# A change to a kernel

A Trainium2 kernel in raw Bass. Each change is traced through the code before it is run; then its result is given, and at the end why.

## The inputs

From the reference program:

~~~python
kernel_name = 'mk_metaformer_d1_conv_nhwc256_r4_10b186'
~~~

The reference program's inputs, by name, type and shape:

~~~text
x: float32 [32, 16, 16, 64]
L0_conv_w_q: float32 [1, 1, 64, 256]
L0_conv_w_k: float32 [1, 1, 64, 256]
L0_conv_w_v: float32 [1, 1, 64, 256]
L0_conv_w_local: float32 [3, 3, 256, 256]
L0_conv_b_local: float32 [256]
L0_conv_w_out: float32 [1, 1, 256, 64]
L0_conv_b_out: float32 [64]
L0_ffn_Wg: float32 [64, 8]
L0_ffn_bg: float32 [8]
L0_ffn_W1: float32 [8, 64, 256]
L0_ffn_b1: float32 [8, 256]
L0_ffn_W2: float32 [8, 256, 64]
L0_ffn_b2: float32 [8, 64]
~~~

## The kernel

This version passes the check below. Parts that the changes do not touch are left out, as marked.

~~~python
import numpy as np
import concourse.bass as bass
from concourse import mybir
from contextlib import ExitStack
F32 = mybir.dt.float32
F16 = mybir.dt.float16
U32 = mybir.dt.uint32
ACT = mybir.ActivationFunctionType
ALU = mybir.AluOpType
AX = mybir.AxisListType
B, HI, WI, C = 32, 16, 16, 64
HEADS, DK, WSZ = 8, 32, 8
HC = HEADS * DK
E, HID = 8, 256
P = 128
WT = WSZ * WSZ
NT = B * HI * WI // P
TG = 4
NG = NT // TG
GT = TG * P
IG = GT // (HI * WI)
PAIRS = HEADS // 2
EP = E // 2
TAPS = 9
PADW = WI + 2
CH = E * HID // P
EPS_C, EPS_T = 1e-6, 1e-5
SCALE = DK ** -0.5
XS = 16.0
WS = 16.0
def at(g, per, extra):
    i, off = g
    static = off * per + extra
    return static if i is None else i * (2 * per) + static
def sh(g, d):
# ... lines 36 to 43 stand in the diff
    return at(g, per, extra)
def wait(eng, sem, value):
    if isinstance(value, int) and value <= 0:
        return
    eng.wait_ge(sem, value)
def steps(eng, body, first, last):
    for s in range(first, 4):
        body((None, s))
    with eng.Fori(2, NG // 2 - 1) as i:
        body((i, 0))
        body((i, 1))
    for s in range(NG - 2, last + 1):
# ... lines 56 to 61 stand in the diff
    with ctx:
        def sb(name, shape, dt=F32):
            return ctx.enter_context(nc.sbuf_tensor(name, shape, dt))
        def sem(name):
            return ctx.enter_context(nc.semaphore(name))
        ident = sb("ident", [P, P])
        ident16 = sb("ident16", [P, P], F16)
        iota8 = sb("iota8", [P, E])
        sel = sb("sel", [2 * E, EP, P], F16)
# ... lines 71 to 76 left out
        wvT = sb("wvT", [P, 2, 2, C])
        wloc = sb("wloc", [P, 2, TAPS, HC])
        wo_sb = sb("wo_sb", [P, 2, C])
        wo_h = sb("wo_h", [DK, HEADS, C])
        vlT = sb("vlT", [P, TAPS, 2, P])
        rows = sb("rows", [23, P])
        cols = sb("cols", [P, 23])
        ybias = sb("ybias", [P, 1])
        bg_sb = sb("bg_sb", [P, E])
# ... lines 86 to 88 left out
        cv32 = sb("cv32", [P, TAPS * C])
        cv = sb("cv", [P, TAPS, 2, C], F16)
        wvo = sb("wvo", [P, PAIRS, C])
        w1_sb = sb("w1_sb", [P, E * HID])
        w1_hi = sb("w1_hi", [P, E * HID], F16)
        w1_lo = sb("w1_lo", [P, E * HID], F16)
        wg_sb = sb("wg_sb", [P, E])
        wg_hl = sb("wg_hl", [P, 2, E], F16)
        w2_sb = sb("w2_sb", [P, E, 2, C])
        x_sb = sb("x_sb", [P, NT, C])
        x1 = sb("x1", [P, NT, C])
        st = sb("st", [P, NT, 6])
        mean = sb("mean", [P, NT])
        rstd = sb("rstd", [P, NT])
        va = sb("va", [P, NT])
        vb = sb("vb", [P, NT])
        vc = sb("vc", [P, NT])
        xn = sb("xn", [P, 2, TG, 2, C])
        hl = sb("hl", [P, 2, TG, 2, C], F16)
        xsp = sb("xsp", [P, 2, IG, PADW, PADW], F16)
        bd = sb("bd", [P, 2, TG * 2, 2, WT])
        bt = sb("bt", [P, 2, TG * 2, P])
# ... lines 111 to 118 left out
        zs = sb("zs", [P, 2, TG, PAIRS, P])
        ys = sb("ys", [P, 2, GT])
        tmp = sb("tmp", [P, 2, TG, C])
        xs2 = sb("xs2", [P, 2, GT], F16)
        lg = sb("lg", [P, 2, TG, E])
# ... lines 124 to 129 left out
        oh = sb("oh", [P, 2, 2, TG, E])
        wd = sb("wd", [P, 2, TG, E])
        wdh = sb("wdh", [P, 2, TG, 2, E], F16)
        wdT = sb("wdT", [2 * E, 2, GT], F16)
        wb = zs[:].rearrange("p b t a c -> p b t (a c)")
        wl = wloc[:].rearrange("p k t o -> p k (t o)")
# ... lines 136 to 139 left out
        banks = [ctx.enter_context(nc.psum_tensor(f"bank{i}", [P, 512], F32)) for i in range(8)]
        wts = sem("wts")
        wts2 = sem("wts2")
        wlocs = sem("wlocs")
        ffnw = sem("ffnw")
        xl = [sem(f"xl{i}") for i in range(4)]
# ... lines 146 to 151 stand in the diff
        w1_ready = sem("w1_ready")
        sq_in = sem("sq_in")
        sq_done = sem("sq_done")
        zeroed = sem("zeroed")
        norm_ready = sem("norm_ready")
        x16_done = sem("x16_done")
        xt32_done = sem("xt32_done")
        xsp_ready = sem("xsp_ready")
        bd_ready = sem("bd_ready")
        a_done = sem("a_done")
        a_ready = sem("a_ready")
        bt_done = sem("bt_done")
        bt_ready = sem("bt_ready")
# ... lines 165 to 173 left out
        z_done = sem("z_done")
        z_ready = sem("z_ready")
        conv_done = sem("conv_done")
        att_done = sem("att_done")
        y_ready = sem("y_ready")
        yt_done = sem("yt_done")
        x1_ready = sem("x1_ready")
        half_ready = sem("half_ready")
        st_ready = sem("st_ready")
# ... lines 183 to 199 left out
        stored = [sem(f"stored{i}") for i in range(2)]
        block = ctx.enter_context(nc.Block())
        x_tiles = x.rearrange("(t p) d -> p t d", p=P)
# ... lines 203 to 211 stand in the diff
        def _(sp):
            QT = NT // 4
            sp.dma_start(wq_sb[:], w_q[0, 0]).then_inc(wts, 16)
            sp.dma_start(wk_sb[:], w_k[0, 0]).then_inc(wts, 16)
# ... lines 216 to 223 stand in the diff
                    b = prv[1] % 2
                    wait(sp, out_ready, at(prv, 1, 1))
                    sp.dma_start(out_tiles[:, bass.ds(idx(prv, TG), TG), :], ob[:, b]).then_inc(stored[b], 16)
            steps(sp, body, 0, NG)
            for b in range(2):
                sp.wait_ge(stored[b], 16 * (NG // 2))
        @block.gpsimd
        def _(pool):
            nc.gpsimd.memset(ident[:], 0.0).then_inc(pself, 1)
            nc.gpsimd.iota(iota8[:], [[1, E]], base=0, channel_multiplier=0,
                           allow_small_or_imprecise_dtypes=True).then_inc(idn, 1)
            pool.wait_ge(pself, 1)
            nc.gpsimd.affine_select(out=ident[:], in_=ident[:], compare_op=ALU.not_equal, fill=1.0, base=0,
                                    pattern=[[-1, P]], channel_multiplier=1).then_inc(idn, 1)
            pool.wait_ge(idn, 2)
# ... lines 239 to 247 stand in the diff
                        continue
                    wait(pool, rs_ready, at(t, TG, v + 1))
                    wait(pool, pt_done, at(t, TG, v - 1))
                    nc.gpsimd.tensor_tensor(pn[:, v % 2, :].rearrange("p (h j) -> p h j", h=HEADS), pe_[:, v % 2],
                                            rs[:, v % 2].unsqueeze(2).broadcast_to([P, HEADS, WT]),
                                            ALU.mult).then_inc(pn_ready, 1)
            steps(pool, body, 0, NG - 1)
            def experts(g):
# ... lines 256 to 260 left out
                nc.gpsimd.tensor_tensor(acc[:, b], yw[:, 0], yw[:, 1], ALU.add).then_inc(acc_ready, 1)
                for p in (2, 3):
                    wait(pool, yw_ready, at(g, EP, p + 1))
                    wait(pool, acc_ready, at(g, 3, p - 1))
                    nc.gpsimd.tensor_tensor(acc[:, b], acc[:, b], yw[:, p], ALU.add).then_inc(acc_ready, 1)
            steps(pool, experts, 0, NG - 1)
        @block.scalar
        def _(act):
            act.dma_start(wo_sb[:], w_out[0, 0].rearrange("(k i) o -> i k o", i=P)).then_inc(wts2, 16)
            act.dma_start(wo_h[:], w_out[0, 0].rearrange("(h d) o -> d h o", d=DK)).then_inc(wts2, 16)
            act.dma_start(rows[0:16, :], b1.rearrange("e (k n) -> (e k) n", n=P)).then_inc(wts2, 16)
            act.dma_start(rows[16:20, :], b2.rearrange("(p e) n -> p (e n)", e=2)).then_inc(wts2, 16)
            act.dma_start(rows[20:22, :], b_local.rearrange("(k n) -> k n", n=P)).then_inc(wts2, 16)
            act.dma_start(rows[22:23, 0:C], b_out.unsqueeze(0)).then_inc(wts2, 16)
# ... lines 275 to 312 stand in the diff
                    t, v = tile(g, u)
                    if real(t):
                        wait(act, sub_ready, at(t, TG, v + 1))
                        wait(act, pn_ready, at(t, TG, v - 1))
                        wait(act, sum_ready, at(t, TG, v - 1))
                        nc.scalar.activation(pe_[:, v % 2], sc[:, v % 2], ACT.Exp,
                                             scale=SCALE / XS / XS).then_inc(exp_ready, 1)
                    t, v = tile(g, u - 2)
                    if real(t):
                        wait(act, pt_done, at(t, TG, v + 1))
                        wait(act, z_done, at(t, TG, v - 1))
                        nc.scalar.copy(pt[:, v % 2], ptb[:].rearrange("p (a b) -> p a b", a=PAIRS)).then_inc(pt_ready, 1)
                    t, v = tile(g, u - 3)
                    if real(t):
                        wait(act, z_done, at(t, TG, v + 1))
                        wait(act, att_done, at(t, 1, -1))
                        nc.scalar.copy(zs[:, t[1] % 2, v], zb[:].rearrange("p (a b) -> p a b", a=PAIRS)).then_inc(z_ready, 1)
                    prv = sh(g, -1)
# ... lines 331 to 341 stand in the diff
                    if real(g):
                        for c in (2 * j, 2 * j + 1):
                            e, k = expert(c)
                            wait(act, h_done, at(g, CH, c + 1))
                            wait(act, ffn2_done, at(g, CH // 2, (c - 4) // 2 + 1))
                            nc.scalar.activation(hh[:, c % 4], hidb[c % 4][:], ACT.Gelu, scale=1.0 / (XS * WS),
                                                 bias=cols[:, 2 * e + k:2 * e + k + 1]).then_inc(gelu_ready, 1)
                    if j == 3 and real(nxt):
                        wait(act, gate_step, at(nxt, GATE, 7))
                        nc.scalar.activation(th[:, nxt[1] % 2], gap[:, nxt[1] % 2], ACT.Tanh, scale=0.5).then_inc(tanh_ready, 1)
                    if j == 5 and real(nxt):
                        wait(act, wt_done, at(nxt, 1, 1))
                        wait(act, wb_done, at(nxt, EP, -EP))
                        nc.scalar.copy(wdT[:, nxt[1] % 2], half(ring[1])[0:2 * E]).then_inc(wt_ready, 1)
                    if j in (6, 7) and real(nxt):
                        for p in (2 * (j - 6), 2 * (j - 6) + 1):
                            wait(act, wb_done, at(nxt, EP, p + 1))
                            wait(act, yw_ready, at(nxt, EP, -EP))
                            nc.scalar.copy(wb[:, nxt[1] % 2, p], ring[p % 2][:]).then_inc(wb_ready, 1)
            steps(act, experts, -1, NG - 1)
        @block.vector
        def _(dve):
            n = [0]
            def link(ins):
# ... lines 366 to 387 stand in the diff
            nc.vector.tensor_copy(wvT[:], banks[3][:, 0:2 * C].rearrange("p (k c) -> p k c", k=2)
                                  .unsqueeze(2).broadcast_to([P, 2, 2, C])).then_inc(prep_cp, 1)
            nc.vector.tensor_copy(cols[:], banks[3][:, 256:256 + 23]).then_inc(prep_cp, 1)
            dve.wait_ge(idn, 3)
            link(nc.vector.tensor_tensor(
                sel[:].rearrange("k p (e c) -> k (p e) c", e=2),
                ident[0:2 * E, 0:E].unsqueeze(2).broadcast_to([2 * E, E, C]),
                ident[0:2 * E, E:2 * E].unsqueeze(2).broadcast_to([2 * E, E, C]), ALU.add))
            dve.wait_ge(prep_pe, 2)
            link(nc.vector.tensor_scalar(g32[:], banks[4][:], WS, None, ALU.mult))
            link(nc.vector.tensor_copy(g_hi[:], g32[:]))
            link(nc.vector.tensor_tensor(g_lo[:], g32[:], g_hi[:], ALU.subtract))
            link(nc.vector.tensor_scalar(wvo[:], banks[5][:, 0:PAIRS * C].rearrange("p (a c) -> p a c", a=PAIRS),
# ... lines 401 to 425 stand in the diff
                    o = xn[:, b, v] if dup else xn[:, b, v, 0]
                    i = src[:, idx(g, TG, v), :]
                    if dup:
                        i = i.unsqueeze(1).broadcast_to([P, 2, C])
                    ins = nc.vector.tensor_scalar(o, i, mean[:, bass.ds(idx(g, TG, v), 1)],
                                                  rstd[:, bass.ds(idx(g, TG, v), 1)], ALU.subtract, ALU.mult)
                ins.then_inc(half_ready, 1)
                wait(dve, half_ready, at(g, 2, hb + 1))
                nc.vector.tensor_copy(hl[:, b, :, 0, :], xn[:, b, :, 0, :]).then_inc(half_ready, 1)
                wait(dve, half_ready, at(g, 2, hb + 2))
                nc.vector.tensor_tensor(hl[:, b, :, 1, :], xn[:, b, :, 0, :], hl[:, b, :, 0, :],
# ... lines 437 to 442 stand in the diff
                        src = dots[v % 2][:].rearrange("p (h j) -> p h j", h=HEADS)
                        wait(dve, dots_done, at(t, TG, v + 1))
                        nc.vector.tensor_reduce(mx[:, v % 2], src, axis=AX.X, op=ALU.max).then_inc(mx_ready, 1)
                        wait(dve, mx_ready, at(t, TG, v + 1))
                        wait(dve, exp_ready, at(t, TG, v - 1))
                        nc.vector.tensor_tensor(sc[:, v % 2], src, mx[:, v % 2].unsqueeze(2).broadcast_to([P, HEADS, WT]),
                                                ALU.subtract).then_inc(sub_ready, 1)
                    t, v = tile(g, u - 1)
                    if real(t):
                        wait(dve, exp_ready, at(t, TG, v + 1))
                        nc.vector.reduce_sum(sm[:, v % 2], pe_[:, v % 2], axis=AX.X).then_inc(sum_ready, 1)
# ... lines 454 to 471 stand in the diff
                        xd = x1[:, bass.ds(idx(prv2, TG), TG), :]
                        nc.vector.tensor_tensor(tmp[:, b], src[:, :, 0], xs, ALU.add).then_inc(x1_ready, 1)
                        wait(dve, x1_ready, at(prv2, 2, 1))
                        nc.vector.tensor_tensor(xd, src[:, :, 1], tmp[:, b], ALU.add).then_inc(x1_ready, 1)
                        wait(dve, x1_ready, at(prv2, 2, 2))
# ... lines 477 to 497 stand in the diff
                    wait(dve, acc_ready, at(t, 3, (-2, -2, -1, 0)[p]))
                    nc.vector.scalar_tensor_tensor(yw[:, p], outb[p % 2][:], cols[:, 16 + p:17 + p], wb[:, t[1] % 2, p],
                                                   ALU.add, ALU.mult).then_inc(yw_ready, 1)
                halves = ring[0][:].rearrange("p (t k c) -> p t k c", t=TG, k=2)
                def residual_high():
                    wait(dve, f_done, at(prv, 1, 1))
                    nc.vector.tensor_tensor(tmp[:, prv[1] % 2], halves[:, :, 0], x1[:, bass.ds(idx(prv, TG), TG), :],
                                            ALU.add).then_inc(o_step, 1)
                def gate():
# ... lines 507 to 513 left out
                    gl = ring[1][:, 0:TG * 2 * E].rearrange("p (t k e) -> p t k e", t=TG, k=2)
                    wait(dve, gate_done, at(nxt, 1, 1))
                    step(nc.vector.scalar_tensor_tensor(lg[:, b], gl[:, :, 0], 1.0 / (XS * WS),
                                                        bg_sb[:].unsqueeze(1).broadcast_to([P, TG, E]), ALU.mult, ALU.add))
                    after()
                    step(nc.vector.scalar_tensor_tensor(lg[:, b], gl[:, :, 1], 1.0 / (XS * WS), lg[:, b], ALU.mult, ALU.add))
                    after()
                    if real(prv):
# ... lines 522 to 525 left out
                    step(nc.vector.tensor_tensor(gap[:, b], top[:, b, :, 1], top[:, b, :, 0], ALU.subtract))
# ... lines 527 to 549 left out
                for j in range(CH // 2):
                    if j == 0:
                        if real(prv):
                            pair_out(prv, 3)
                        if real(nxt):
                            wait(dve, xt2_done, at(nxt, 1, 1))
                            wait(dve, h_done, at(nxt, CH, -CH))
                            nc.vector.tensor_copy(xs2[:, nxt[1] % 2], half(ring[0])).then_inc(xs2_ready, 1)
                    if j in (2, 4, 6) and real(g):
                        pair_out(g, j // 2 - 1)
                    if j == 3:
                        if real(nxt):
                            gate()
                        elif real(prv):
                            residual_high()
                        if real(prv):
                            b = prv[1] % 2
                            wait(dve, stored[b], at(sh(prv, -b), 8, 0))
                            wait(dve, o_step, at(prv, 1, 1))
                            nc.vector.tensor_tensor(ob[:, b], halves[:, :, 1], tmp[:, b], ALU.add).then_inc(out_ready, 1)
                    if j == 7 and real(nn):
                        wait(dve, xt2_done, at(nn, 1, -1))
                        normalise(nn, x1, False, NT + 2 * NG)
            steps(dve, experts, -2, NG)
        @block.tensor
        def _(pe):
# ... lines 576 to 578 left out
            for bank, w in ((banks[0], wq_sb), (banks[1], wk_sb), (banks[2], wv_sb)):
                for h in range(HEADS):
                    nc.tensor.transpose(bank[0:DK, h * C:(h + 1) * C], w[:, h * DK:(h + 1) * DK], ident[0:C, 0:C])
            for k in range(2):
                nc.tensor.transpose(banks[3][:, k * C:(k + 1) * C], wv_sb[:, k * P:(k + 1) * P], ident[0:C, 0:C])
            nc.tensor.transpose(banks[3][:, 256:256 + 23], rows[:], ident[0:23, 0:23]).then_inc(prep_pe, 1)
            pe.wait_ge(prep_cp, 5)
            for h in range(HEADS):
                nc.tensor.matmul(banks[4][:, h * C:(h + 1) * C], wqT[:, h].rearrange("p a c -> p (a c)"), wkT[:, h],
                                 start=True, stop=True)
            for h in range(HEADS):
                o = (h % 2) * C
                nc.tensor.matmul(banks[5][o:o + C, (h // 2) * C:(h // 2 + 1) * C], wvTh[:, h], wo_h[:, h],
                                 start=True, stop=True)
# ... lines 593 to 624 stand in the diff
                        b = t[1] % 2
                        if v == 0:
                            wait(pe, a_ready, at(t, PAIRS, PAIRS))
                            wait(pe, bd_ready, at(t, 2, 2))
                        wait(pe, sub_ready, at(t, TG, v - 1))
                        for pr in range(PAIRS):
                            for w in range(2):
                                last = nc.tensor.matmul(
                                    dots[v % 2][w * WT:(w + 1) * WT, pr * P:(pr + 1) * P],
# ... lines 634 to 699 stand in the diff
                    if real(t):
                        wait(pe, pn_ready, at(t, TG, v + 1))
                        wait(pe, pt_ready, at(t, TG, v))
                        for pr in range(PAIRS):
                            last = nc.tensor.transpose(ptb[:, pr * P:(pr + 1) * P], pn[:, v % 2, pr * P:(pr + 1) * P], ident[:])
                        last.then_inc(pt_done, 1)
                    t, v = tile(g, u - 3)
                    if real(t):
                        wait(pe, pt_ready, at(t, TG, v + 1))
                        wait(pe, bt_ready, at(t, 2, 2))
                        wait(pe, z_ready, at(t, TG, v))
                        zo = zb[:].rearrange("p (a y n c) -> p a y n c", a=PAIRS, y=WSZ, n=2)
                        for w in range(2):
                            last = nc.tensor.matmul(zo[:, :, :, w, :], bt[:, t[1] % 2, 2 * v + w],
                                                    pt[:, v % 2, :, w * WT:(w + 1) * WT], start=True, stop=True)
# ... lines 715 to 720 stand in the diff
                    for c in (2 * j, 2 * j + 1):
                        e, k = expert(c)
                        hf = (e % 2) * C
# ... lines 724 to 726 left out
                        last = nc.tensor.matmul(outb[(c // 4) % 2][hf:hf + C, :], w2_sb[:, e, k], hh[:, c % 4],
                                                start=(k == 0), stop=(k == 1))
                    last.then_inc(ffn2_done, 1)
                for j in range(CH // 2):
                    if real(g):
                        for c in (2 * j, 2 * j + 1):
# ... lines 733 to 737 left out
                            nc.tensor.matmul(hidb[c % 4][:], w1_hi[:, o:o + P], xs2[:, g[1] % 2], start=True, stop=False)
                            nc.tensor.matmul(hidb[c % 4][:], w1_lo[:, o:o + P], xs2[:, g[1] % 2], start=False,
                                             stop=True).then_inc(h_done, 1)
                    if j == 0 and real(prv):
                        ffn2(prv, CH // 2 - 1)
                    if j > 0 and real(g):
                        ffn2(g, j - 1)
                    if j == 0 and real(nxt):
                        wait(pe, norm_ready, at(nxt, 1, NG + 1))
                        wait(pe, wb_ready, at(nxt, EP, -1))
                        for k in range(TG):
                            last = nc.tensor.transpose(half(ring[0])[:, k * P:(k + 1) * P],
                                                       hl[:, nxt[1] % 2, k].rearrange("p a c -> p (a c)"), ident16[:])
                        last.then_inc(xt2_done, 1)
                    if j == 1 and real(nxt):
                        wait(pe, xs2_ready, at(nxt, 1, 1))
                        wait(pe, wb_ready, at(nxt, EP, 0))
                        for v in range(TG):
                            last = nc.tensor.matmul(ring[1][:, v * 2 * E:(v + 1) * 2 * E], xs2[:, nxt[1] % 2, v * P:(v + 1) * P],
                                                    wg_hl[:].rearrange("p k e -> p (k e)"), start=True, stop=True)
                        last.then_inc(gate_done, 1)
                    if j == 3 and real(prv):
                        wait(pe, acc_ready, at(prv, 3, 3))
                        if not real(nxt):
                            wait(pe, out_ready, at(prv, 1, 0))
                            wait(pe, wb_ready, EP * NG)
                        for k in range(TG):
                            last = nc.tensor.transpose(ring[0][:, k * P:(k + 1) * P], acc[:, prv[1] % 2, k * P:(k + 1) * P], ident[:])
                        last.then_inc(f_done, 1)
                    if j == 5 and real(nxt):
                        wait(pe, gate_step, at(nxt, GATE, GATE))
                        for k in range(TG):
                            last = nc.tensor.transpose(half(ring[1])[0:2 * E, k * P:(k + 1) * P],
                                                       wdh[:, nxt[1] % 2, k].rearrange("p a e -> p (a e)"), ident16[:])
                        last.then_inc(wt_done, 1)
                    if j in (6, 7) and real(nxt):
                        for p in (2 * (j - 6), 2 * (j - 6) + 1):
                            wait(pe, wt_ready, at(nxt, 1, 1))
                            if p == 0:
                                wait(pe, out_ready, at(prv, 1, 1))
# ... lines 778 to 798 left out
~~~

## The check

Each version is built for the chip and then run in the instruction-level simulator with its race detector on. The run must end, and the outputs must be finite and agree with the reference within bounds. A version can fail by a data race, a semaphore race, a deadlock, NaN or inf, wrong values, a read of memory that it has not written, or a refusal by the build. The simulator fills memory that was never written with NaN and refuses most reads of bytes that still belong to an earlier tile.

## Change 1, to the kernel above

~~~diff
--- before.py
+++ after.py
@@ -36,8 +36,8 @@
     return (g[0], g[1] + d)
 def real(g):
     return g[0] is not None or 0 <= g[1] < NG
-def is_first(g):
-    return g[0] is None and g[1] == 0
+def is_step(g, s):
+    return g[0] is None and g[1] == s
 def tile(g, u):
     return sh(g, u // TG), u % TG
 def idx(g, per, extra=0):
@@ -56,6 +56,7 @@
         body((None, s))
 def expert(c):
     return 2 * (c // 4) + c % 2, (c % 4) // 2
+N2 = NT - 4 * TG
 GATE = 21
 def program(nc, x, w_q, w_k, w_v, w_local, b_local, w_out, b_out, wg, bg, w1, b1, w2, b2, out):
     ctx = ExitStack()
@@ -146,6 +147,7 @@
         idn = sem("idn")
         prep_pe = sem("prep_pe")
         prep_cp = sem("prep_cp")
+        vl_ready = sem("vl_ready")
         dself = sem("dself")
         pself = sem("pself")
         aself = sem("aself")
@@ -203,9 +205,13 @@
         out_tiles = out.rearrange("(t p) d -> p t d", p=P)
         dots = [banks[0], banks[1]]
         ptb, zb = banks[2], banks[3]
+        attb = banks[4]
+        BTA, BTB, X16, XT32, A0, A1, YT, A2, A3 = range(9)
+        turn = [banks[5 + k % 3] for k in range(9)]
+        a_turn = (A0, A1, A2, A3)
+        hidb = [banks[i] for i in range(4)]
         outb = [banks[4], banks[5]]
         ring = [banks[6], banks[7]]
-        hidb = [banks[i] for i in range(4)]
         def half(bank):
             return bank[:, 0:256].bitcast(F16)
         @block.sync
@@ -216,8 +222,13 @@
             sp.dma_start(wv_sb[:], w_v[0, 0]).then_inc(wts, 16)
             for q in range(4):
                 sp.dma_start(x_sb[:, q * QT:(q + 1) * QT, :], x_tiles[:, q * QT:(q + 1) * QT, :]).then_inc(xl[q], 16)
-            for k in range(2):
-                sp.dma_start(wloc[:, k], w_local.rearrange("a b i o -> i (a b) o")[k * P:(k + 1) * P]).then_inc(wlocs, 16)
+                if q == 0:
+                    for k in range(2):
+                        sp.dma_start(wloc[:, k], w_local.rearrange("a b i o -> i (a b) o")[k * P:(k + 1) * P]).then_inc(wlocs, 16)
+            for h in range(2):
+                sp.dma_start(w1_sb[h * C:(h + 1) * C, :].rearrange("c (e n) -> c e n", e=E),
+                             w1.rearrange("e c n -> c e n")).then_inc(ffnw, 16)
+            sp.dma_start(w2_sb[:], w2.rearrange("e (k n) c -> n e k c", n=P)).then_inc(ffnw, 16)
             def body(g):
                 prv = sh(g, -1)
                 if real(prv):
@@ -239,9 +250,10 @@
             nc.gpsimd.tensor_copy(ident16[:], ident[:]).then_inc(idn, 1)
             nc.gpsimd.memset(xsp[:], 0.0).then_inc(zeroed, 1)
             nc.gpsimd.memset(bd[:], 0.0).then_inc(zeroed, 1)
-            pool.wait_ge(w1_ready, 2)
-            nc.gpsimd.tensor_tensor(w1_lo[:], w1_sb[:], w1_hi[:], ALU.subtract).then_inc(w1_ready, 1)
             def body(g):
+                if is_step(g, 2):
+                    pool.wait_ge(w1_ready, 2)
+                    nc.gpsimd.tensor_tensor(w1_lo[:], w1_sb[:], w1_hi[:], ALU.subtract).then_inc(w1_ready, 1)
                 for u in range(TG):
                     t, v = tile(g, u)
                     if not real(t):
@@ -275,38 +287,48 @@
             act.dma_start(rows[22:23, C:P], b_out.unsqueeze(0)).then_inc(wts2, 16)
             act.dma_start(bg_sb[:], bg.unsqueeze(0).broadcast_to([P, E])).then_inc(ffnw, 16)
             for h in range(2):
-                act.dma_start(w1_sb[h * C:(h + 1) * C, :].rearrange("c (e n) -> c e n", e=E),
-                              w1.rearrange("e c n -> c e n")).then_inc(ffnw, 16)
                 act.dma_start(wg_sb[h * C:(h + 1) * C, :], wg).then_inc(ffnw, 16)
-            act.dma_start(w2_sb[:], w2.rearrange("e (k n) c -> n e k c", n=P)).then_inc(ffnw, 16)
             act.wait_ge(prep_pe, 1)
             nc.scalar.copy(wkT[:], banks[1][0:DK, :].rearrange("p (h c) -> p h c", h=HEADS)).then_inc(prep_cp, 1)
             nc.scalar.copy(wvTh[:], banks[2][0:DK, :].rearrange("p (h c) -> p h c", h=HEADS)).then_inc(prep_cp, 1)
-            act.wait_ge(ffnw, 16 * 6)
-            nc.scalar.mul(w1_sb[:], w1_sb[:], WS).then_inc(w1_ready, 1)
-            act.wait_ge(w1_ready, 1)
-            nc.scalar.copy(w1_hi[:], w1_sb[:]).then_inc(w1_ready, 1)
             act.wait_ge(sq_in, 1)
-            nc.scalar.sqrt(vb[:], va[:]).then_inc(sq_done, 1)
+            nc.scalar.sqrt(vb[:, 0:NT // 4], va[:, 0:NT // 4]).then_inc(sq_done, 1)
             def body(g):
                 nxt = sh(g, 1)
+                if is_step(g, 0):
+                    for k in range(TAPS):
+                        act.wait_ge(prep_pe, 3 + k)
+                        nc.scalar.copy(vlT[:, k], banks[2 + k % 2][:, 0:2 * P].rearrange("p (a b) -> p a b", a=2)).then_inc(vl_ready, 1)
+                        if k == 4:
+                            act.wait_ge(sq_in, 2)
+                            nc.scalar.sqrt(vb[:, NT // 4:], va[:, NT // 4:]).then_inc(sq_done, 1)
+                    act.wait_ge(prep_pe, 3 + TAPS)
+                    nc.scalar.mul(cv32[:, 0:8 * C], banks[4][:], WS).then_inc(vl_ready, 1)
+                    nc.scalar.mul(cv32[:, 8 * C:], banks[1][:, 0:C], WS).then_inc(vl_ready, 1)
+                if is_step(g, 2):
+                    act.wait_ge(ffnw, 16 * 6)
+                    nc.scalar.mul(w1_sb[:], w1_sb[:], WS).then_inc(w1_ready, 1)
+                    act.wait_ge(w1_ready, 1)
+                    nc.scalar.copy(w1_hi[:], w1_sb[:]).then_inc(w1_ready, 1)
+                if is_step(g, NG - 1):
+                    act.wait_ge(sq_in, 3)
+                    nc.scalar.sqrt(vb[:, 0:N2], va[:, 0:N2]).then_inc(sq_done, 1)
                 for u in range(TG):
                     if real(nxt):
-                        if u == 0:
+                        if u == 1:
                             wait(act, x16_done, at(nxt, 1, 1))
                             wait(act, conv_done, at(nxt, 1, -1))
-                            if is_first(nxt):
+                            if is_step(nxt, 0):
                                 act.wait_ge(zeroed, 1)
                             b = nxt[1] % 2
-                            src = half(ring[nxt[1] % 2])
+                            src = half(turn[X16])
                             nc.scalar.copy(xsp[:, b, :, 1:1 + HI, 1:1 + WI],
                                            src.rearrange("p (m y c) -> p m y c", m=IG, y=HI)).then_inc(xsp_ready, 1)
-                        if u in (1, 2):
-                            for pr in (2 * (u - 1), 2 * (u - 1) + 1):
+                        if u in (2, 3):
+                            for pr in (2 * (u - 2), 2 * (u - 2) + 1):
                                 wait(act, a_done, at(nxt, PAIRS, pr + 1))
                                 wait(act, dots_done, at(nxt, TG, -TG))
-                                k = (2, 3, 5, 6)[pr]
-                                src = ring[(k + nxt[1]) % 2]
+                                src = turn[a_turn[pr]]
                                 dst = aa[:, nxt[1] % 2, pr, :].rearrange("p (n ty c) -> p ty n c", n=2, c=WSZ)
                                 nc.scalar.mul(dst, src[:].rearrange("p (ty n c) -> p ty n c", n=2, c=WSZ),
                                               1.0 / WS).then_inc(a_ready, 1)
@@ -331,11 +353,10 @@
                     if u == TG - 1 and real(prv):
                         wait(act, att_done, at(prv, 1, 1))
                         wait(act, yt_done, at(prv, 1, -1))
-                        src = outb[prv[1] % 2]
-                        nc.scalar.activation(ys[:, prv[1] % 2, :], src[:], ACT.Identity, scale=1.0 / (XS * WS), bias=ybias[:, 0:1]).then_inc(y_ready, 1)
+                        nc.scalar.activation(ys[:, prv[1] % 2, :], attb[:], ACT.Identity, scale=1.0 / (XS * WS), bias=ybias[:, 0:1]).then_inc(y_ready, 1)
             steps(act, body, -1, NG)
-            act.wait_ge(sq_in, 2)
-            nc.scalar.sqrt(vb[:], va[:]).then_inc(sq_done, 1)
+            act.wait_ge(sq_in, 4)
+            nc.scalar.sqrt(vb[:, N2:], va[:, N2:]).then_inc(sq_done, 1)
             def experts(g):
                 nxt = sh(g, 1)
                 for j in range(CH // 2):
@@ -366,22 +387,28 @@
                 n[0] += 1
                 ins.then_inc(dself, 1)
                 dve.wait_ge(dself, n[0])
-            def rsqrt(eps, count):
-                me, qe, mo, qo = st[:, :, 1], st[:, :, 2], st[:, :, 4], st[:, :, 5]
-                link(nc.vector.tensor_tensor(mean[:], me, mo, ALU.add))
-                link(nc.vector.tensor_tensor(va[:], me, mo, ALU.subtract))
-                link(nc.vector.tensor_tensor(vb[:], qe, qo, ALU.add))
-                link(nc.vector.tensor_scalar(mean[:], mean[:], 0.5, None, ALU.mult))
-                link(nc.vector.tensor_tensor(va[:], va[:], va[:], ALU.mult))
-                link(nc.vector.tensor_scalar(vb[:], vb[:], 1.0 / C, eps, ALU.mult, ALU.add))
-                link(nc.vector.scalar_tensor_tensor(vc[:], va[:], 0.25, vb[:], ALU.mult, ALU.add))
-                nc.vector.tensor_copy(va[:], vc[:]).then_inc(sq_in, 1)
+            def rsqrt(eps, count, lo, hi):
+                me, qe, mo, qo = (st[:, lo:hi, k] for k in (1, 2, 4, 5))
+                m, r, a, b_, v = (t[:, lo:hi] for t in (mean, rstd, va, vb, vc))
+                link(nc.vector.tensor_tensor(m, me, mo, ALU.add))
+                link(nc.vector.tensor_tensor(a, me, mo, ALU.subtract))
+                link(nc.vector.tensor_tensor(b_, qe, qo, ALU.add))
+                link(nc.vector.tensor_scalar(m, m, 0.5, None, ALU.mult))
+                link(nc.vector.tensor_tensor(a, a, a, ALU.mult))
+                link(nc.vector.tensor_scalar(b_, b_, 1.0 / C, eps, ALU.mult, ALU.add))
+                link(nc.vector.scalar_tensor_tensor(v, a, 0.25, b_, ALU.mult, ALU.add))
+                nc.vector.tensor_copy(a, v).then_inc(sq_in, 1)
                 dve.wait_ge(sq_done, count)
-                link(nc.vector.reciprocal(rstd[:], vb[:]))
-                link(nc.vector.tensor_tensor(vb[:], rstd[:], rstd[:], ALU.mult))
-                link(nc.vector.tensor_tensor(va[:], vb[:], vc[:], ALU.mult))
-                link(nc.vector.tensor_scalar(va[:], va[:], -0.5 * XS, 1.5 * XS, ALU.mult, ALU.add))
-                link(nc.vector.tensor_tensor(rstd[:], rstd[:], va[:], ALU.mult))
+                link(nc.vector.reciprocal(r, b_))
+                link(nc.vector.tensor_tensor(b_, r, r, ALU.mult))
+                link(nc.vector.tensor_tensor(a, b_, v, ALU.mult))
+                link(nc.vector.tensor_scalar(a, a, -0.5 * XS, 1.5 * XS, ALU.mult, ALU.add))
+                link(nc.vector.tensor_tensor(r, r, a, ALU.mult))
+            def statistics(q):
+                dve.wait_ge(xl[q], 16)
+                with dve.Fori(0, NT // 16) as i:
+                    for v in range(4):
+                        nc.vector.bn_stats(st[:, q * 16 + i * 4 + v, :], x_sb[:, q * 16 + i * 4 + v, :]).then_inc(half_ready, 1)
             dve.wait_ge(prep_pe, 1)
             nc.vector.tensor_copy(wqT[:], banks[0][0:DK, :].rearrange("p (h c) -> p h c", h=HEADS)
                                   .unsqueeze(2).broadcast_to([DK, HEADS, 2, C])).then_inc(prep_cp, 1)
@@ -401,25 +428,9 @@
                                          WS, None, ALU.mult))
             link(nc.vector.memset(ybias[:], 0.0))
             nc.vector.tensor_tensor(ybias[0:C, :], banks[5][0:C, 256:257], cols[0:C, 22:23], ALU.add).then_inc(prep_cp, 1)
-            for q in range(4):
-                dve.wait_ge(xl[q], 16)
-                with dve.Fori(0, NT // 16) as i:
-                    for v in range(4):
-                        nc.vector.bn_stats(st[:, q * 16 + i * 4 + v, :], x_sb[:, q * 16 + i * 4 + v, :]).then_inc(half_ready, 1)
-            dve.wait_ge(half_ready, NT)
-            rsqrt(EPS_C, 1)
-            for k in range(TAPS):
-                dve.wait_ge(prep_pe, 3 + k)
-                nc.vector.tensor_copy(vlT[:, k], banks[6 + k % 2][:, 0:2 * P].rearrange("p (a b) -> p a b", a=2)).then_inc(prep_cp, 1)
-            dve.wait_ge(prep_pe, 3 + TAPS)
-            link(nc.vector.tensor_scalar(cv32[:, 0:8 * C], banks[0][:], WS, None, ALU.mult))
-            link(nc.vector.tensor_scalar(cv32[:, 8 * C:], banks[1][:, 0:C], WS, None, ALU.mult))
-            link(nc.vector.tensor_copy(cv[:, :, 0, :], cv32[:].rearrange("p (t c) -> p t c", t=TAPS)))
-            link(nc.vector.tensor_tensor(cv[:, :, 1, :], cv32[:].rearrange("p (t c) -> p t c", t=TAPS), cv[:, :, 0, :], ALU.subtract))
-            dve.wait_ge(ffnw, 16 * 6)
-            link(nc.vector.tensor_scalar(wg_sb[:], wg_sb[:], WS, None, ALU.mult))
-            link(nc.vector.tensor_copy(wg_hl[:, 0], wg_sb[:]))
-            nc.vector.tensor_tensor(wg_hl[:, 1], wg_sb[:], wg_hl[:, 0], ALU.subtract).then_inc(prep_cp, 1)
+            statistics(0)
+            dve.wait_ge(half_ready, NT // 4)
+            rsqrt(EPS_C, 1, 0, NT // 4)
             def normalise(g, src, dup, hb):
                 b = g[1] % 2
                 for v in range(TG):
@@ -437,6 +448,23 @@
                                         ALU.subtract).then_inc(norm_ready, 1)
             def body(g):
                 nxt, prv2, nn = sh(g, 1), sh(g, -2), sh(g, 2)
+                if is_step(g, 0):
+                    for q in range(1, 4):
+                        statistics(q)
+                    dve.wait_ge(half_ready, NT + 2 * 2)
+                    rsqrt(EPS_C, 2, NT // 4, NT)
+                    dve.wait_ge(vl_ready, TAPS + 2)
+                    cvt = cv32[:].rearrange("p (t c) -> p t c", t=TAPS)
+                    link(nc.vector.tensor_copy(cv[:, :, 0, :], cvt))
+                    nc.vector.tensor_tensor(cv[:, :, 1, :], cvt, cv[:, :, 0, :], ALU.subtract).then_inc(prep_cp, 1)
+                if is_step(g, 3):
+                    dve.wait_ge(ffnw, 16 * 6)
+                    link(nc.vector.tensor_scalar(wg_sb[:], wg_sb[:], WS, None, ALU.mult))
+                    link(nc.vector.tensor_copy(wg_hl[:, 0], wg_sb[:]))
+                    nc.vector.tensor_tensor(wg_hl[:, 1], wg_sb[:], wg_hl[:, 0], ALU.subtract).then_inc(prep_cp, 1)
+                if is_step(g, NG - 1):
+                    dve.wait_ge(st_ready, N2 // TG)
+                    rsqrt(EPS_T, 3, 0, N2)
                 for u in range(TG):
                     t, v = tile(g, u)
                     if real(t):
@@ -454,18 +482,18 @@
                         wait(dve, sum_ready, at(t, TG, v + 1))
                         wait(dve, pn_ready, at(t, TG, v - 1))
                         nc.vector.reciprocal(rs[:, v % 2], sm[:, v % 2]).then_inc(rs_ready, 1)
-                    if u == 0 and real(nxt):
+                    if u == 1 and real(nxt):
                         b = nxt[1] % 2
-                        src = ring[(1 + nxt[1]) % 2][:].rearrange("p (t y n c) -> p t y n c", t=TG, y=WSZ, n=2)
+                        src = turn[XT32][:].rearrange("p (t y n c) -> p t y n c", t=TG, y=WSZ, n=2)
                         dst = bd[:, b].rearrange("p (t n) k (y c) -> p t y n k c", n=2, y=WSZ)
                         wait(dve, xt32_done, at(nxt, 1, 1))
                         wait(dve, dots_done, at(nxt, TG, -TG))
-                        if is_first(nxt):
+                        if is_step(nxt, 0):
                             dve.wait_ge(zeroed, 2)
                         for k in range(2):
                             nc.vector.tensor_copy(dst[k * C:(k + 1) * C, :, :, :, k, :], src[k * C:(k + 1) * C]).then_inc(bd_ready, 1)
-                    if u == 1 and real(prv2):
-                        src = ring[(4 + g[1] + 1) % 2][:].rearrange("p (t k c) -> p t k c", t=TG, k=2)
+                    if u == 2 and real(prv2):
+                        src = turn[YT][:].rearrange("p (t k c) -> p t k c", t=TG, k=2)
                         b = prv2[1] % 2
                         wait(dve, yt_done, at(prv2, 1, 1))
                         xs = x_sb[:, bass.ds(idx(prv2, TG), TG), :]
@@ -477,21 +505,22 @@
                         for v in range(TG):
                             ins = nc.vector.bn_stats(st[:, idx(prv2, TG, v), :], x1[:, idx(prv2, TG, v), :])
                         ins.then_inc(st_ready, 1)
+                    if u == 0 and real(g):
+                        for k in range(2):
+                            wait(dve, bt_done, at(g, 2, k + 1))
+                            wait(dve, z_done, at(g, TG, -TG))
+                            nc.vector.tensor_copy(bt[:, g[1] % 2, k * TG:(k + 1) * TG],
+                                                  turn[BTA + k][:].rearrange("p (a b) -> p a b", a=TG)).then_inc(bt_ready, 1)
                     if u == 3:
-                        if real(nxt):
-                            for k in range(2):
-                                wait(dve, bt_done, at(nxt, 2, k + 1))
-                                wait(dve, z_done, at(nxt, TG, -TG))
-                                nc.vector.tensor_copy(bt[:, nxt[1] % 2, k * TG:(k + 1) * TG],
-                                                      ring[(7 + k + nxt[1]) % 2][:].rearrange("p (a b) -> p a b", a=TG)).then_inc(bt_ready, 1)
                         if real(nn):
                             wait(dve, xt32_done, at(nn, 1, -1))
-                            normalise(nn, x_sb, True, NT)
+                            normalise(nn, x_sb, True, NT // 4 if g[0] is None and g[1] < 0 else NT)
             steps(dve, body, -2, NG + 1)
-            dve.wait_ge(st_ready, NG)
-            rsqrt(EPS_T, 2)
             def experts(g):
                 nxt, nn, prv = sh(g, 1), sh(g, 2), sh(g, -1)
+                if is_step(g, 0):
+                    dve.wait_ge(st_ready, NG)
+                    rsqrt(EPS_T, 4, N2, NT)
                 def pair_out(t, p):
                     wait(dve, ffn2_done, at(t, CH // 2, 2 * p + 2))
                     wait(dve, wb_ready, at(t, EP, p + 1))
@@ -593,32 +622,35 @@
             for k in range(2):
                 last = nc.tensor.matmul(banks[5][0:C, 256:257], wo_sb[:, k], cols[:, 20 + k:21 + k], start=(k == 0), stop=(k == 1))
             last.then_inc(prep_pe, 1)
-            pe.wait_ge(wlocs, 32)
-            for k in range(TAPS):
-                if k >= 2:
-                    pe.wait_ge(prep_cp, 6 + k - 1)
-                for oc in range(2):
-                    for ic in range(2):
-                        last = nc.tensor.matmul(banks[6 + k % 2][:, oc * P:(oc + 1) * P], wloc[:, ic, k, oc * P:(oc + 1) * P],
-                                                wvT[:, ic].rearrange("p a c -> p (a c)"), start=(ic == 0), stop=(ic == 1))
+            pe.wait_ge(prep_cp, 6)
+            def conv_weights():
+                pe.wait_ge(wlocs, 32)
+                for k in range(TAPS):
+                    if k >= 2:
+                        pe.wait_ge(vl_ready, k - 1)
+                    for oc in range(2):
+                        for ic in range(2):
+                            last = nc.tensor.matmul(banks[2 + k % 2][:, oc * P:(oc + 1) * P], wloc[:, ic, k, oc * P:(oc + 1) * P],
+                                                    wvT[:, ic].rearrange("p a c -> p (a c)"), start=(ic == 0), stop=(ic == 1))
+                    last.then_inc(prep_pe, 1)
+                pe.wait_ge(vl_ready, TAPS)
+                for k in range(TAPS):
+                    for oc in range(2):
+                        last = nc.tensor.matmul(banks[4 if k < 8 else 1][:, (k % 8) * C:(k % 8 + 1) * C], vlT[:, k, oc], wo_sb[:, oc],
+                                                start=(oc == 0), stop=(oc == 1))
                 last.then_inc(prep_pe, 1)
-            pe.wait_ge(prep_cp, 6 + TAPS)
-            for k in range(TAPS):
-                for oc in range(2):
-                    last = nc.tensor.matmul(banks[k // 8][:, (k % 8) * C:(k % 8 + 1) * C], vlT[:, k, oc], wo_sb[:, oc],
-                                            start=(oc == 0), stop=(oc == 1))
-            last.then_inc(prep_pe, 1)
-            pe.wait_ge(prep_cp, 7 + TAPS)
+                pe.wait_ge(vl_ready, TAPS + 2)
             def do_a(nxt, pr):
-                k = (2, 3, 5, 6)[pr]
                 b = nxt[1] % 2
-                bank = ring[(k + nxt[1]) % 2]
+                bank = turn[a_turn[pr]]
                 rhs = xsp[:, b, :, 1:1 + HI, 1:1 + WI]
                 for hv, wsp in enumerate((g_hi, g_lo)):
                     last = nc.tensor.matmul(bank[:], wsp[:, pr * P:(pr + 1) * P], rhs, start=(hv == 0), stop=(hv == 1))
                 last.then_inc(a_done, 1)
             def body(g):
                 nxt, prv, prv2 = sh(g, 1), sh(g, -1), sh(g, -2)
+                if is_step(g, 0):
+                    conv_weights()
                 for u in range(TG):
                     t, v = tile(g, u)
                     if real(t):
@@ -634,66 +666,67 @@
                                     aa[:, b, pr, w * TG * WT + v * WT:w * TG * WT + (v + 1) * WT],
                                     bd[:, b, 2 * v + w].rearrange("p a j -> p (a j)"), start=True, stop=True)
                         last.then_inc(dots_done, 1)
-                    b1_ = nxt[1] % 2
-                    if u == 0 and real(nxt):
-                        wait(pe, norm_ready, at(nxt, 1, 1))
-                        wait(pe, bt_ready, at(nxt, 2, -1))
-                        for k in range(TG):
-                            last = nc.tensor.transpose(half(ring[b1_])[:, k * P:(k + 1) * P],
-                                                       hl[:, b1_, k].rearrange("p a c -> p (a c)"), ident16[:])
-                        last.then_inc(x16_done, 1)
-                        wait(pe, bt_ready, at(nxt, 2, 0))
-                        for k in range(TG):
-                            last = nc.tensor.transpose(ring[(1 + b1_) % 2][:, k * P:(k + 1) * P],
-                                                       xn[:, b1_, k].rearrange("p a c -> p (a c)"), ident[:])
-                        last.then_inc(xt32_done, 1)
+                    nb = nxt[1] % 2
+                    if u == 0 and real(g):
+                        for k in range(2):
+                            if k == 0 and real(sh(g, -3)):
+                                wait(pe, x1_ready, at(sh(g, -3), 2, 2))
+                            if k == 1:
+                                wait(pe, a_ready, at(g, PAIRS, 3))
+                            for a in range(TG):
+                                last = nc.tensor.transpose(turn[BTA + k][:, a * P:(a + 1) * P],
+                                                           bd[:, g[1] % 2, k * TG + a].rearrange("p a j -> p (a j)"), ident[:])
+                            last.then_inc(bt_done, 1)
                     if u == 1:
+                        if real(prv):
+                            wait(pe, y_ready, at(prv, 1, 0))
+                            if is_step(prv, 0):
+                                pe.wait_ge(prep_cp, 7)
+                            for k in range(TAPS):
+                                rhs = xsp[:, prv[1] % 2, :, k // 3:k // 3 + HI, k % 3:k % 3 + WI]
+                                last = nc.tensor.matmul(attb[:], cv[:, k].rearrange("p a c -> p (a c)"), rhs,
+                                                        start=(k == 0), stop=False, skip_group_check=True)
+                            last.then_inc(conv_done, 1)
+                        if real(nxt):
+                            wait(pe, norm_ready, at(nxt, 1, 1))
+                            wait(pe, a_ready, at(nxt, PAIRS, 0))
+                            for k in range(TG):
+                                last = nc.tensor.transpose(half(turn[X16])[:, k * P:(k + 1) * P],
+                                                           hl[:, nb, k].rearrange("p a c -> p (a c)"), ident16[:])
+                            last.then_inc(x16_done, 1)
+                            wait(pe, bt_ready, at(nxt, 2, -1))
+                            for k in range(TG):
+                                last = nc.tensor.transpose(turn[XT32][:, k * P:(k + 1) * P],
+                                                           xn[:, nb, k].rearrange("p a c -> p (a c)"), ident[:])
+                            last.then_inc(xt32_done, 1)
+                    if u == 2:
                         if real(nxt):
                             wait(pe, xsp_ready, at(nxt, 1, 1))
+                            wait(pe, bt_ready, at(nxt, 2, 0))
                             do_a(nxt, 0)
-                            wait(pe, bd_ready, at(nxt, 2, 2))
                             do_a(nxt, 1)
                         if real(prv2):
                             if real(nxt):
-                                wait(pe, a_ready, at(nxt, PAIRS, 1))
+                                wait(pe, bd_ready, at(nxt, 2, 2))
                             else:
                                 wait(pe, bt_ready, 2 * NG)
-                                wait(pe, x1_ready, at(prv2, 2, -2))
+                                wait(pe, x1_ready, at(prv2, 2, 0))
                             wait(pe, y_ready, at(prv2, 1, 1))
-                            bank = ring[(4 + g[1] + 1) % 2]
                             for k in range(TG):
-                                last = nc.tensor.transpose(bank[:, k * P:(k + 1) * P], ys[:, prv2[1] % 2, k * P:(k + 1) * P], ident[:])
+                                last = nc.tensor.transpose(turn[YT][:, k * P:(k + 1) * P], ys[:, prv2[1] % 2, k * P:(k + 1) * P], ident[:])
                             last.then_inc(yt_done, 1)
-                    if u == 2:
-                        if real(nxt):
-                            wait(pe, a_ready, at(nxt, PAIRS, 2))
-                            do_a(nxt, 2)
-                            wait(pe, a_ready, at(nxt, PAIRS, 1))
-                            if real(prv2):
-                                wait(pe, x1_ready, at(prv2, 2, 2))
-                            do_a(nxt, 3)
-                        if real(g):
-                            wait(pe, y_ready, at(g, 1, -1))
-                            for k in range(TAPS):
-                                rhs = xsp[:, g[1] % 2, :, k // 3:k // 3 + HI, k % 3:k % 3 + WI]
-                                last = nc.tensor.matmul(outb[g[1] % 2][:], cv[:, k].rearrange("p a c -> p (a c)"), rhs,
-                                                        start=(k == 0), stop=False, skip_group_check=True)
-                            last.then_inc(conv_done, 1)
                     if u == 3:
                         if real(nxt):
-                            for k in range(2):
-                                wait(pe, a_ready, at(nxt, PAIRS, 3 + k))
-                                for a in range(TG):
-                                    last = nc.tensor.transpose(ring[(7 + k + b1_) % 2][:, a * P:(a + 1) * P],
-                                                               bd[:, b1_, k * TG + a].rearrange("p a j -> p (a j)"), ident[:])
-                                last.then_inc(bt_done, 1)
+                            wait(pe, a_ready, at(nxt, PAIRS, 1))
+                            do_a(nxt, 2)
+                            wait(pe, a_ready, at(nxt, PAIRS, 2))
+                            do_a(nxt, 3)
                         if real(prv):
                             wait(pe, z_ready, at(prv, TG, TG))
                             for k in range(2):
                                 for hf in range(2):
                                     pr = 2 * hf + k
-                                    rhs = zs[:, prv[1] % 2, :, pr, :]
-                                    last = nc.tensor.matmul(outb[prv[1] % 2][hf * C:(hf + 1) * C, :], wvo[:, pr], rhs,
+                                    last = nc.tensor.matmul(attb[hf * C:(hf + 1) * C, :], wvo[:, pr], zs[:, prv[1] % 2, :, pr, :],
                                                             start=False, stop=(k == 1), skip_group_check=True)
                             last.then_inc(att_done, 1)
                     t, v = tile(g, u - 2)
@@ -715,6 +748,7 @@
                         last.then_inc(z_done, 1)
             steps(pe, body, -1, NG + 1)
             pe.wait_ge(w1_ready, 3)
+            pe.wait_ge(prep_cp, 8)
             def experts(g):
                 nxt, prv = sh(g, 1), sh(g, -1)
                 def ffn2(t, j):
~~~

### Trace

1. The diff in order.
   - `is_first` becomes `is_step(g, s)`; `N2 = NT - 4*TG` and `vl_ready` are new.
   - `turn` puts nine PSUM uses on banks 5,6,7; `attb` is bank 4.
   - SP: `wloc` loads earlier, and w1/w2 loads move here.
   - Pool: `w1_lo` moves to step 2.
   - ACT: `vlT`, `cv32` and a second sqrt go into step 0, w1 scaling into step 2, sqrt 3 into step NG-1. After the steps it waits `sq_in` 4.
   - DVE: `rsqrt` takes a column range. `statistics` is split, `cv` moves to step 0, `wg` to step 3, rsqrt 3 to step NG-1 and rsqrt 4 into `experts` at g=0. `bt` moves to u=0 and bd to u=1.
   - PE: `conv_weights` runs at step 0, the bank order is new, conv is one step later, and there is a `prep_cp` 8 wait.

2. Constants: NT = 64, TG = 4, NG = 16, N2 = 48. `steps` is static for g ≤ 3, a loop for 4..13, and static from 14. Every `is_step` value (0, 2, 3, 15) falls in a static part.

3. Bank turns: BTA 5, BTB 6, X16 7, XT32 5, A0 6, A1 7, YT 5, A2 6, A3 7. Does each new writer wait for the last reader?
   - BTA(g) follows YT(g-3): `x1_ready` at (g-3,2,2) covers both reads. For g < 3 the last reader is bd, covered by `bd_ready` at v=0.
   - BTB follows A2(g): `a_ready` 4g+3.
   - X16 follows A3(g): `a_ready` 4(g+1).
   - XT32 follows BTA(g): `bt_ready` 2g+1.
   - A0 follows BTB: `bt_ready` 2(g+1). A1 follows X16: `xsp_ready`.
   - YT follows XT32: `bd_ready`. In the tail, `bt_ready` 32 and `x1_ready` 2·prv2 do it.
   - A2 and A3 follow A0 and A1: `a_ready` 4nxt+1 and 4nxt+2.

   All nine are closed by those lines.

4. Bank 4: conv(prv) at u=1 waits `y_ready` ≥ prv, so ACT has finished reading group prv-1. The att matmuls of prv follow on PE at u=3. At prv = 0, `prep_cp` 7 guards `cv`, and the end of `conv_weights` waits `vl_ready` 11, after ACT read bank 4. Ordered.

5. `conv_weights`: taps alternate banks 2 and 3. Tap k ≥ 2 waits `vl_ready` k-1, the reader of tap k-2. `prep_pe` is 2 before it, 3..11 for the taps and 12 at the end; ACT waits 3+k, then 3+9. The earlier readers of banks 1..3 are within `prep_cp` 5. The counts agree.

6. `prep_cp`: wkT and wvTh from ACT, wqT, wvT and cols from DVE give 5; ybias 6; cv 7; wg 8. PE waits 6, 7 and 8. `ffnw`: three DMAs on SP and three on ACT give 96 = 16·6. As the Trainium skill's DMA page says, only the full count means that all data landed, and that is what is waited for.

7. `half_ready`: statistics(0) adds 4·4 = 16. Normalise of groups 0 and 1 uses base 16 and reaches 20. Statistics 1..3 add 48, giving 68 = NT+4, the waited value. Group 2 then waits 4+64+1 = 69, the next increment. Over the phase the total is 64+32 = 96, the base `NT + 2 * NG` of the expert phase.

8. Step 0 cycle check. DVE raises `sq_in` 2 before waiting `sq_done` 2. ACT serves it at k == 4, needing taps 0..4 from PE, and PE needs only `vl_ready` from ACT. DVE waits `vl_ready` 11 afterwards. No cycle. PE, ACT and DVE step -1 need nothing from step 0.

9. Moved buffer reuse. xsp for nxt waits `conv_done` ≥ g, and conv(g-1) is issued just before X16(nxt). bd waits for all dots of g-1, the last of which follow that group's BT on PE. bt waits `z_done` 4g-4, covering group g-2. Pool's w1_lo waits `w1_ready` 2 from ACT's step 2, whose earlier work needs only earlier Pool steps.

10. rsqrt 3 at step 15: `st_ready` 12 is met, since groups 0..12 are done by the end of step 14. No conv-phase normalise remains (the last is g=13, nn=15). ACT reaches step 15 using only step 14 work of DVE, then does sqrt on `[:, 0:48]` and raises `sq_done` 3. Closed.

11. rsqrt 4: who raises `sq_in` to 4, and when? ACT, after `steps(act, body, -1, NG)`, runs `act.wait_ge(sq_in, 4)` before any `experts` call. On DVE the fourth increment is inside `if is_step(g, 0): ... rsqrt(EPS_T, 4, N2, NT)`, and `steps(dve, experts, -2, NG)` first runs g=-2 and g=-1. Can DVE get through g=-1 without ACT's experts?

12. DVE experts(-2) only normalises group 0, as `nn` is real: rstd 0..3 come from rsqrt 3. DVE experts(-1): nxt = 0 is real. At j=0 it waits `xt2_done` 1, given by PE experts(-1) after `norm_ready` 17, and copies xs2. At j=3 it calls `gate()`, which waits `gate_done` 1 (PE at j=1, after xs2) and computes lg, top and gap.

13. Gap's tanh is done by ACT in experts(-1) at j == 3: `wait(act, gate_step, at(nxt, GATE, 7))`, then `activation(th[...], gap[...], ACT.Tanh ...)` raising `tanh_ready`. The gate has 21 steps, and PE at j == 5 of g=-1 waits `gate_step` 21 before transposing `wdh`. The weights wd/wdh follow from th. The lines holding DVE's `tanh_ready` wait are left out, but the printed j loop calls nothing except `gate()` that could finish these steps for nxt.

14. Hence DVE in experts(-1) waits for ACT's tanh of group 0. ACT is parked at `sq_in` ≥ 4 with `sq_in` at 3. The fourth increment stands behind that gate in DVE's in-order stream. PE stops at `gate_step` 21. The cycle is DVE → ACT → DVE. In the old code rsqrt stood before DVE's experts, matching ACT's place; only the DVE side moved.

15. Other expert-phase entries: bank 6 and 7 last readers are covered by `bt_ready` 32 and `a_ready` 64, and bank 4 and 5 by `y_ready` 16 and DVE's order before xs2. No race precedes the stall in the printed lines. The forecast is a deadlock at the start of the expert phase, on every schedule; the remaining doubt is the unseen placement of the tanh wait.

Verdict before the run: it deadlocks (chance of passing: 5 in 100).

### Result

The version deadlocked.

~~~text
DeadlockException: Deadlock detected!
simulate(): machine quiescent with 42 timeline(s) still parked — deadlock:
  core 0 I-241: parked on SemWait { wait: SyncWait { sync_type: semaphore, id: 158, ant_name: Some("yw_ready"), wait_mode: sem_ge_imm, wait_value: Some(2), wait_reg: None }, receive_overhead_ns: 35 }
  core 0 I-2765: parked on SemWait { wait: SyncWait { sync_type: semaphore, id: 150, ant_name: Some("tanh_ready"), wait_mode: sem_ge_imm, wait_value: Some(1), wait_reg: None }, receive_overhead_ns: 7 }
[cut]
~~~

## Trying a fix

Steps 11 and 14 found it. `tanh_ready` 1 likely belongs to DVE's left-out gate wait; `yw_ready` 2 is likely Pool waiting downstream; the rest is cut. With DVE's `rsqrt` left late, ACT's `sq_in` 4 wait must follow the tanh in `experts(-1)`. Moving it beside DVE's late `rsqrt` keeps that deferral.

~~~diff
--- before.py
+++ after.py
@@ -356,8 +356,9 @@
                         nc.scalar.activation(ys[:, prv[1] % 2, :], attb[:], ACT.Identity, scale=1.0 / (XS * WS), bias=ybias[:, 0:1]).then_inc(y_ready, 1)
             steps(act, body, -1, NG)
-            act.wait_ge(sq_in, 4)
-            nc.scalar.sqrt(vb[:, N2:], va[:, N2:]).then_inc(sq_done, 1)
             def experts(g):
                 nxt = sh(g, 1)
+                if is_step(g, 0):
+                    act.wait_ge(sq_in, 4)
+                    nc.scalar.sqrt(vb[:, N2:], va[:, N2:]).then_inc(sq_done, 1)
                 for j in range(CH // 2):
                     if real(g):
~~~

ACT can now give tanh, `wdT` and `wb` for group 0 in `experts(-1)`. DVE then reaches `experts(0)`, raises `sq_in` to 4 before any other work there, and ACT answers with `sq_done` 4. Counts stay the same, and both places run once in static steps. Groups 0 and 1 use statistics from the third `rsqrt`. The remaining risk is a race or wait in left-out expert lines that the deadlock hid. Chance of passing: 88 in 100.

The patched version passed the check.

The run confirms that the wait, moved to ACT's `is_step(g, 0)`, lets both engines reach `experts(0)`, and that no fault was hidden behind the stall in the simulator; the patched version was not run on a chip. The patch cures the fault. It keeps DVE's late `rsqrt` and all counts and gives up no part of the change. The owners named for `tanh_ready` and `yw_ready` were guesses at left-out lines.

## Why change 1 failed

The deciding rule comes from the code: each engine runs its program in order, so two waits that each stand before the other's increment never end. Before the change `rsqrt(EPS_T, 2)` stood ahead of `steps(dve, experts, -2, NG)`, facing ACT's wait. A chip would hang too (not run). The hang page of the Trainium skill names unsatisfiable semaphore waits as a usual cause.

The trace in hindsight. The forecast was right and by the real cause. Steps 11 to 14 decided it. The recount agrees: `half_ready` 16 + 4 + 48 = 68 and 96 at the end, `ffnw` 96, `prep_cp` 8, `st_ready` 12 for N2 = 48. Steps 13 and 14 rested on DVE's `tanh_ready` wait, which is in left-out lines; the message shows a park on that semaphore but names no engine, and the pass after only ACT's wait and its square root were moved bears the reading out. PE's stop at `gate_step` 21 in step 14 is inferred, as the printed message does not show it. The pass of the patched version supports, in the simulator, the closed checks of steps 3 to 10 and the bank handover of step 15.

To carry over. When one side of a two-engine exchange moves into a pipelined loop body, list what the moved side's engine needs from the partner before it reaches its new place, in the iterations g=-2 and g=-1 here. The partner's wait must stand after all of that work. The same iteration is one place that serves here, not the only one.
